# A change to a kernel

A Trainium2 kernel in Tile for eight cores. Each change is traced through the code before it is run; then its result is given, and at the end why.

## The inputs

From the reference program:

~~~python
kernel_name = 'mk_xattn_ffn_d1_seqx_r4_429465'
~~~

The reference program's inputs, by name, type and shape, before any split over the cores:

~~~text
x: bfloat16 [32, 256, 256]
ctx_1024: bfloat16 [32, 256, 256]
L0_xattn_wq: bfloat16 [256, 256]
L0_xattn_bq: bfloat16 [256]
L0_xattn_wk: bfloat16 [256, 256]
L0_xattn_bk: bfloat16 [256]
L0_xattn_wv: bfloat16 [256, 256]
L0_xattn_bv: bfloat16 [256]
L0_xattn_wo: bfloat16 [256, 256]
L0_xattn_bo: bfloat16 [256]
L0_ffn_Wg: bfloat16 [8, 256]
L0_ffn_W1: bfloat16 [8, 512, 256]
L0_ffn_b1: bfloat16 [8, 512]
L0_ffn_A1: bfloat16 [8, 16, 256]
L0_ffn_B1: bfloat16 [8, 512, 16]
L0_ffn_W2: bfloat16 [8, 256, 512]
L0_ffn_b2: bfloat16 [8, 256]
L0_ffn_A2: bfloat16 [8, 16, 512]
L0_ffn_B2: bfloat16 [8, 256, 16]
L0_ffn_W3: bfloat16 [8, 512, 256]
L0_ffn_b3: bfloat16 [8, 512]
L0_ffn_A3: bfloat16 [8, 16, 256]
L0_ffn_B3: bfloat16 [8, 512, 16]
~~~

## The kernel

This version passes the check below. Parts that the changes do not touch are left out, as marked.

~~~python
import numpy as np
import concourse.bass as bass
import concourse.tile as tile
from concourse import mybir
from contextlib import ExitStack
BF = mybir.dt.bfloat16
FP = mybir.dt.float16
F32 = mybir.dt.float32
I32 = mybir.dt.int32
U32 = mybir.dt.uint32
ALU = mybir.AluOpType
ACTF = mybir.ActivationFunctionType
AX = mybir.AxisListType.X
G8 = ("core_a", "core_b", "hbm")
GROUPS = [list(range(8))]
SAFE_BOUND = 70.0
def input_shard_spec():
    spec = {"x": (G8, None, None), "ctx_1024": (G8, None, None)}
    for n in ("W1", "A1", "B1", "W2", "A2", "B2", "W3", "A3", "B3"):
        spec["L0_ffn_" + n] = (G8, None, None)
    for n in ("b1", "b3"):
# ... lines 22 to 40 stand in the diff
    xin, cin = ins["x"], ins["ctx_1024"]
    A = {k[len("L0_xattn_"):]: v for k, v in ins.items() if k.startswith("L0_xattn_")}
# ... lines 43 to 49 stand in the diff
        cp = es.enter_context(tc.sbuf_pool(name="const", bufs=1))
        wp = es.enter_context(tc.sbuf_pool(name="wall", bufs=1))
        ld_cm = tc.sbuf_pool(name="ld", bufs=1)
        ld = ld_cm.__enter__()
        wqT = cp.tile([128, 2, 16, 32], FP, name="wqT")
        wkT = cp.tile([128, 2, 16, 32], BF, name="wkT")
        va = cp.tile([128, NB, 2, 16, 17], BF, name="va")
        warm = ld.tile([128, 512], BF, name="warm")
        nc.vector.memset(warm[:], 0.0)
# ... lines 59 to 65 stand in the diff
        xr = xin.rearrange("b (i p) d -> p (b i) d", p=128)
        cr = cin.rearrange("b (i p) d -> p (b i) d", p=128)
        bqc = ld.tile([128, 2], BF, name="bqc")
        nc.sync.dma_start(out=x_sb[:, 0:4, :], in_=xr[:, 0:4, :])
        nc.scalar.dma_start(out=cst[:], in_=const_d[:, :])
        nc.gpsimd.dma_start(out=bqc[:], in_=A["bq"].rearrange("(c p) -> p c", p=128))
        nc.sync.dma_start(out=wn["wk"][:], in_=A["wk"].rearrange("(c p) d -> p c d", p=128))
# ... lines 73 to 77 left out
        bvc = cp.tile([128, 2], BF, name="bvc")
        nc.gpsimd.dma_start(out=bvc[:], in_=A["bv"].rearrange("(c p) -> p c", p=128))
        bor = cp.tile([1, 256], BF, name="bor")
        nc.gpsimd.dma_start(out=bor[:], in_=A["bo"].rearrange("(o d) -> o d", o=1))
        wgn = cp.tile([8, 256], BF, name="wgn")
        nc.gpsimd.dma_start(out=wgn[:], in_=M["Wg"][:, :])
        w1n = ld.tile([128, 4, 256], BF, name="w1n")
        w3n = ld.tile([128, 4, 256], BF, name="w3n")
        w2n = ld.tile([128, 2, 512], BF, name="w2n")
# ... lines 87 to 91 left out
        for k, n in (("B1", 4), ("B3", 4), ("B2", 2)):
            bn[k] = ld.tile([128, n, 16], BF, name="n_" + k)
            nc.sync.dma_start(out=bn[k][:], in_=M[k].rearrange("e (c p) r -> p (e c) r", p=128))
        an = {}
        for k in ("A1", "A3"):
            an[k] = ld.tile([16, 256], BF, name="n_" + k)
            nc.sync.dma_start(out=an[k][:], in_=M[k].rearrange("e r d -> (e r) d"))
        an["A2"] = ld.tile([16, 512], BF, name="n_A2")
        nc.sync.dma_start(out=an["A2"][:], in_=M["A2"].rearrange("e r h -> (e r) h"))
        bcol = {}
        for k in ("b1", "b3"):
            bcol[k] = ld.tile([128, 4], BF, name="n_" + k)
# ... lines 104 to 119 stand in the diff
        idh = cp.tile([128, 128], FP, name="idh")
        onesr = cp.tile([1, 128], BF, name="onesr")
        neghalf = cp.tile([128, 8], F32, name="neghalf")
        nc.gpsimd.memset(onesr[:], 1.0)
        nc.gpsimd.memset(neghalf[:], -0.5)
        nc.vector.tensor_copy(idh[:], idf)
        nc.vector.tensor_copy(idb[:], idf)
        wvT = cp.tile([128, 2, 256], BF, name="wvT")
        woT = cp.tile([128, 2, 256], BF, name="woT")
        wgT = cp.tile([128, 2, 8], FP, name="wgT")
        bop = cp.tile([128, 256], F32, name="bop")
        wall = wp.tile([128, 8, 3072], FP, name="wall")
        wmine = wp.tile([128, 3072], FP, name="wmine")
        qT = cp.tile([128, NB, 4, 256], FP, name="qT")
        kT = cp.tile([128, NB, 4, 256], FP, name="kT")
        xres = cp.tile([128, 8, 256], F32, name="xres")
        x2 = cp.tile([128, 8, 256], F32, name="x2")
# ... lines 137 to 144 stand in the diff
        nc.gpsimd.memset(onesb[:], 1.0)
        nc.vector.tensor_copy(triub[:], cst[:, 133:261])
        nc.vector.tensor_copy(trib[:], cst[0:8, 272:288])
        iota8 = cst[:, 264:272]
        def ln_stats(wk, src, nm):
            st = wk.tile([128, 2, 6], F32, name="st" + nm, tag="st")
            mv = wk.tile([128, 2, 2], F32, name="mv" + nm, tag="mv")
# ... lines 152 to 156 left out
            nc.gpsimd.tensor_scalar(rs[:], mv[:, :, 1], 1e-5, None, ALU.add)
            nc.gpsimd.tensor_tensor(rs[:], rs[:], neghalf[:, 0:2], ALU.pow)
            return mv, rs
        def ln_norm(src, dst, mv, rs):
            for i in range(2):
                nc.vector.tensor_scalar(dst[:, i, :], src[:, i, :], mv[:, i, 0:1], rs[:, i:i + 1], ALU.subtract, ALU.mult)
            nc.vector.memset(dst[:, :, 255:256], 1.0)
        safe = cp.tile([1, 1], I32, name="safe")
        with tc.psum_pool(name="p0", bufs=1) as pp, tc.sbuf_pool(name="s0", bufs=2) as wk, tc.manual_schedule():
            wps = pp.tile([128, 512], F32, name="wps", tag="nq", bufs=1)
            for _ in range(9):
                nc.tensor.matmul(wps[:], lhsT=warm[:, 0:128], rhs=warm[:], start=True, stop=True)
            wqf = ld.tile([128, 2, 256], FP, name="wqf")
            wql = cp.tile([128, 2], F32, name="wql")
            def wtrans(k, dst, src, dt, idn):
                t_ps = pp.tile([128, 2, 256], dt, name="t_ps", tag="t", bufs=2)
# ... lines 173 to 175 left out
                if k in ("wq", "wk"):
                    for dc in range(2):
                        o_ = dst[:, dc, :, 0:16]
                        i_ = t_ps[:, dc, :].rearrange("p (h r) -> p h r", r=16)
                        if k == "wk":
                            nc.scalar.copy(o_, i_)
                        else:
                            nc.vector.tensor_scalar(o_, i_, 0.25, None, ALU.mult)
                else:
                    nc.vector.tensor_copy(dst[:], t_ps[:])
            xv = [x_sb[:, 2 * b:2 * b + 2, :] for b in range(NB)]
# ... lines 187 to 189 left out
            def d_norm(b):
                xns[b] = wk.tile([128, 2, 256], FP, name="xn")
                ln_norm(xv[b], xns[b], *lns[b])
            def trans_c(b):
                cb = c_sb[:, 2 * b:2 * b + 2, :]
                cTs[b] = wk.tile([128, 2, 256], BF, name="cT")
                t2 = pp.tile([128, 2, 256], BF, name="t2", tag="t", bufs=2)
                for i in range(2):
                    for dc in range(2):
                        nc.tensor.transpose(t2[:, dc, i * 128:(i + 1) * 128], cb[:, i, dc * 128:(dc + 1) * 128], idb[:])
                nc.scalar.copy(cTs[b][:], t2[:])
            def trans_x(b):
                xnTs[b] = wk.tile([128, 2, 256], FP, name="xnT")
                t1 = pp.tile([128, 2, 256], FP, name="t1", tag="t", bufs=2)
                for i in range(2):
                    for dc in range(2):
                        nc.tensor.transpose(t1[:, dc, i * 128:(i + 1) * 128], xns[b][:, i, dc * 128:(dc + 1) * 128], idh[:])
                nc.vector.tensor_copy(xnTs[b][:], t1[:])
            def proj(b, w_, s_, d_):
                for gp in range(2):
                    pj = pp.tile([128, 2, 256], F32, name="pj", tag="pj", bufs=4)
                    for k in range(2):
                        g = gp * 2 + k
                        for dc in range(2):
                            nc.tensor.matmul(pj[:, k, :],
                                             lhsT=w_[:, dc, 4 * g:4 * g + 4, :].rearrange("p h r -> p (h r)"),
                                             rhs=s_[:, dc, :], start=(dc == 0), stop=(dc == 1))
                    if d_ is kT:
                        nc.scalar.activation(d_[:, b, 2 * gp:2 * gp + 2, :], pj[:], ACTF.Identity, bias=kaug)
                    else:
                        nc.scalar.copy(d_[:, b, 2 * gp:2 * gp + 2, :], pj[:])
            def proj_v(b):
                pv = pp.tile([128, 2, 256], F32, name="pv", tag="pj", bufs=4)
                for tt in range(2):
                    for dc in range(2):
                        nc.tensor.matmul(pv[:, tt, :], lhsT=cTs[b][:, dc, tt * 128:(tt + 1) * 128], rhs=wvT[:, dc, :],
                                         start=(dc == 0), stop=(dc == 1))
                nc.vector.tensor_copy(va[:, b, :, :, 0:16], pv[:].rearrange("p t (h r) -> p t h r", r=16))
            nsq = pp.tile([128, 2, NB, 2, 16], F32, name="nsq", tag="nq", bufs=1)
            sqs = {}
            def square(b, j):
                t = (qT, kT)[j]
                sqs[b, j] = wk.tile([128, 4, 256], BF, name="sq%d" % j, bufs=NB)
                (nc.gpsimd if j and b < 2 else nc.vector).tensor_tensor(sqs[b, j][:], t[:, b], t[:, b], ALU.mult)
# ... lines 234 to 258 left out
            def w_acc(wi, dc):
                wf, af, bt = bts[wi]
                acc = pp.tile([128, 512], F32, name="acc", tag="pj", bufs=4)
                nc.tensor.matmul(acc[:], lhsT=af[:, dc * 128:(dc + 1) * 128], rhs=bt[:], start=True, stop=False,
                                 skip_group_check=True)
# ... lines 264 to 274 left out
            def w2_acc(hp):
                bt2 = bts[2]
                acc = pp.tile([128, 512], F32, name="acc2", tag="pj", bufs=4)
                for k in range(2):
# ... lines 279 to 281 left out
                    for dc in range(2):
                        nc.tensor.matmul(acc[:, k * 256 + dc * 128:k * 256 + (dc + 1) * 128],
                                         lhsT=w2n[:, dc, hc * 128:(hc + 1) * 128], rhs=idb[:],
                                         start=False, stop=(k == 1 and dc == 1), skip_group_check=True)
                nc.scalar.copy(wmine[:, 2048 + hp * 512:2048 + (hp + 1) * 512], acc[:])
            def out_weights():
                wtrans("wo", woT, wn["wo"], BF, idb)
                bvr = wk.tile([128, 2, 128], BF, name="bvr", bufs=1)
                nc.vector.tensor_copy(bvr[:], bvc[:].unsqueeze(2).to_broadcast([128, 2, 128]))
                bo_ps = pp.tile([128, 256], F32, name="bo_ps", tag="nq2", bufs=1)
# ... lines 292 to 295 left out
                wgf = wk.tile([8, 256], FP, name="wgf", bufs=1)
                wgl = wk.tile([8, 1], F32, name="wgl", bufs=1)
                nc.vector.tensor_copy(wgl[:], wgn[:, 255:256])
                nc.vector.tensor_scalar(wgf[:], wgn[:], wgl[:, 0:1], None, ALU.subtract)
                g_ps = pp.tile([128, 2, 8], FP, name="g_ps", tag="t", bufs=2)
                for dc in range(2):
                    nc.tensor.transpose(g_ps[:, dc, :], wgf[:, dc * 128:(dc + 1) * 128], idh[0:8, 0:8])
# ... lines 303 to 305 left out
            for c in range(2):
                nc.vector.tensor_scalar(wqf[:, c, :], wn["wq"][:, c, :], wql[:, c:c + 1], None, ALU.subtract)
            nc.vector.tensor_copy(wqf[:, :, 255], bqc[:])
            wtrans("wk", wkT, wn["wk"], BF, idb)
# ... lines 310 to 312 left out
            wtrans("wq", wqT, wqf, FP, idh)
            wtrans("wv", wvT, wn["wv"], BF, idb)
            proj(0, wkT, cTs[0], kT)
            for b in range(NB):
                trans_x(b)
                if b + 1 < NB:
# ... lines 319 to 322 left out
                proj(b, wqT, xnTs[b], qT)
                if b + 2 < NB:
# ... lines 325 to 329 left out
                if b + 1 < NB:
                    proj(b + 1, wkT, cTs[b + 1], kT)
            for b in range(NB):
# ... lines 333 to 335 left out
            nc.vector.reduce_max(nm2[:], nsq[:].rearrange("p j b s h -> p j (b s h)"), axis=AX)
            nt_ = pp.tile([1, 2, 128], F32, name="nt_", tag="nq2", bufs=1)
# ... lines 338 to 340 left out
            nc.vector.reduce_max(nm1[:], nt_[:], axis=AX)
            bmx = wk.tile([1, 1], F32, name="bmx")
            nc.vector.tensor_tensor(bmx[:], nm1[:, 0:1], nm1[:, 1:2], ALU.mult)
            nc.vector.tensor_scalar(safe[:], bmx[:], SAFE_BOUND * SAFE_BOUND, None, ALU.is_le)
# ... lines 345 to 352 left out
            for hp in range(2):
                w2_acc(hp)
        ld_cm.__exit__(None, None, None)
        sv = nc.values_load(safe[0:1, 0:1], min_val=0, max_val=1)
        with tc.If(sv < 1, preferred_fallthrough_block=False):
            with tc.psum_pool(name="pm", bufs=2) as pp, tc.sbuf_pool(name="sm", bufs=2) as wk:
                for b in range(NB):
                    for sc in range(2):
                        m = wk.tile([128, 4, 4], F32, name="m")
                        for g in range(4):
                            s_ps = pp.tile([128, 4, 512], F32, name="ms", bufs=1)
                            for hh in range(4):
                                nc.tensor.matmul(s_ps[:, hh, 0:256],
                                                 lhsT=qT[32 * hh:32 * hh + 32, b, g, sc * 128:(sc + 1) * 128],
                                                 rhs=kT[32 * hh:32 * hh + 32, b, g, :], start=True, stop=True)
                            nc.vector.reduce_max(m[:, g, :], s_ps[:, :, 0:256], axis=AX)
                        mz = wk.tile([128, 4, 4, 32], FP, name="mz")
                        nc.vector.memset(mz[:], 0.0)
                        nc.vector.tensor_scalar(mz[:, :, :, 16], m[:], -1.0, None, ALU.mult)
                        mt = pp.tile([128, 4, 128], FP, name="mt")
                        for g in range(4):
                            nc.tensor.transpose(mt[:, g, :], mz[:, g, :, :].rearrange("p h r -> p (h r)"), idh[:])
                        q_ = qT[:, b, :, sc * 128:(sc + 1) * 128]
                        nc.vector.tensor_tensor(q_, q_, mt[:], ALU.add)
# ... lines 377 to 386 stand in the diff
        (wrecv,) = cc.sems
        winc = []
        out_r = out.rearrange("(r b) (i p) d -> b p r i d", r=8, p=128)
# ... lines 390 to 395 stand in the diff
            def at(u, f, *a):
                todo.setdefault(u, []).append((f, a))
            st_, gTs = {}, {}
            def p_tr(b):
                oT = wk.tile([128, 2, 256], FP, name="oT")
                t3 = pp.tile([128, 2, 256], FP, name="t3", tag="mm", bufs=2)
                for dc in range(2):
                    for i in range(2):
                        nc.tensor.transpose(t3[:, dc, i * 128:(i + 1) * 128], st_[b][:, i, dc * 128:(dc + 1) * 128], idh[:])
                nc.vector.tensor_copy(oT[:], t3[:])
                st_[b] = oT
            def p_out(b):
                oT = st_[b]
                po = pp.tile([128, 2, 256], F32, name="po", tag="mm", bufs=2)
                for sc in range(2):
                    for dc in range(2):
                        nc.tensor.matmul(po[:, sc, :], lhsT=oT[:, dc, sc * 128:(sc + 1) * 128], rhs=woT[:, dc, :],
                                         start=(dc == 0), stop=(dc == 1))
                x2b = x2[:, 2 * b:2 * b + 2, :]
                nc.vector.tensor_tensor(x2b, po[:], xres[:, 2 * b:2 * b + 2, :], ALU.add)
                zb = z[:, 2 * b:2 * b + 2, :]
                ln_norm(x2b, zb, *ln_stats(wk, x2b, "b"))
            def p_zt(b):
                zb = z[:, 2 * b:2 * b + 2, :]
                zT = wk.tile([128, 2, 256], FP, name="zT")
                t4 = pp.tile([128, 2, 256], FP, name="t4", tag="mm", bufs=2)
                for i in range(2):
                    for dc in range(2):
                        nc.tensor.transpose(t4[:, dc, i * 128:(i + 1) * 128], zb[:, i, dc * 128:(dc + 1) * 128], idh[:])
                nc.vector.tensor_copy(zT[:], t4[:])
                st_[b] = zT
            def p_lg(b):
                zT = st_[b]
                lg = pp.tile([128, 2, 8], F32, name="lg", tag="mm", bufs=2)
                for i in range(2):
                    for dc in range(2):
                        nc.tensor.matmul(lg[:, i, :], lhsT=zT[:, dc, i * 128:(i + 1) * 128], rhs=wgT[:, dc, :],
# ... lines 433 to 436 left out
                ix = wk.tile([128, 2, 8], U32, name="ix")
# ... lines 438 to 443 left out
                ohb = oh[:, 2 * b:2 * b + 2, :, :]
                nc.vector.tensor_tensor(ohb, iota8.unsqueeze(1).unsqueeze(1).to_broadcast([128, 2, 2, 8]),
                                        ixf[:].unsqueeze(3).to_broadcast([128, 2, 2, 8]), ALU.is_equal)
                nc.vector.tensor_tensor(mask[:, 2 * b:2 * b + 2, :], ohb[:, :, 0, :], ohb[:, :, 1, :], ALU.add)
                dd = wk.tile([128, 2], F32, name="dd")
                nc.vector.tensor_tensor(dd[:], mx[:, :, 0], mx[:, :, 1], ALU.subtract)
                st_[b] = dd
# ... lines 451 to 470 stand in the diff
                nc.vector.tensor_scalar(wb[:, :, 0], th[:], 0.5, 0.5, ALU.mult, ALU.add)
                nc.vector.tensor_scalar(wb[:, :, 1], th[:], -0.5, 0.5, ALU.mult, ALU.add)
                gp = wk.tile([128, 2, 2, 8], F32, name="gp")
                nc.gpsimd.tensor_tensor(gp[:], oh[:, 2 * b:2 * b + 2], wb.unsqueeze(3).to_broadcast([128, 2, 2, 8]), ALU.mult)
                nc.gpsimd.tensor_tensor(gates[:, 2 * b:2 * b + 2, :], gp[:, :, 0, :], gp[:, :, 1, :], ALU.add)
            def p_b2a(b):
                gT_ps = pp.tile([8, 256], F32, name="gT_ps", tag="mm", bufs=2)
                for i in range(2):
                    nc.tensor.transpose(gT_ps[:, i * 128:(i + 1) * 128], gates[:, 2 * b + i, :], idf)
                gTs[b] = wk.tile([8, 256], BF, name="gT")
                nc.vector.tensor_copy(gTs[b][:], gT_ps[:])
            def p_b2b(b):
                b_ps = pp.tile([128, 2, 256], F32, name="b_ps", tag="mm", bufs=2)
                for i in range(2):
                    nc.tensor.matmul(b_ps[:, i, :], lhsT=gTs[b][:, i * 128:(i + 1) * 128], rhs=b2n[:], start=True, stop=True)
# ... lines 486 to 579 stand in the diff
                for v in (u,):
                    b, hp = v // 8, v % 8
                    hq = hp // 4
                    if hp % 4 == 0:
                        o_ps[0] = pp.tile([128, 2, 8, 17], F32, name="o", tag="o", bufs=2)
                    pT = pTs.pop(v)
                    for j in range(2):
# ... lines 587 to 593 stand in the diff
                            st_[b] = wk.tile([128, 2, 256], FP, name="osb")
                        rc = wk.tile([128, 2, 8], F32, name="rc", tag="rc")
                        nc.vector.reciprocal(rc[:], o_ps[0][:, :, :, 16])
                        nc.vector.tensor_tensor(st_[b][:, :, hq * 128:(hq + 1) * 128].rearrange("p s (h r) -> p s h r", r=16),
                                                o_ps[0][:, :, :, 0:16],
# ... lines 599 to 683 stand in the diff
                    inc = cc.remote_dma_broadcast_einops(every[:], ob[:].rearrange("p i d -> p (i d)"), remote_sem=recv,
                                                         repeat="R p f -> S p R f")
# ... lines 686 to 703 stand in the diff
~~~

## The check

Each version is built for the chip and then run in the instruction-level simulator with its race detector on. The run must end, and the outputs must be finite and agree with the reference within bounds. A version can fail by a data race, a semaphore race, a deadlock, NaN or inf, wrong values, a read of memory that it has not written, or a refusal by the build. The simulator fills memory that was never written with NaN and refuses most reads of bytes that still belong to an earlier tile. Tile gives a tile its slot at its first write; tiles of one tag take their slots in the order in which the code first writes them, while other ready work may be reordered; a deadlock over slots is found when the kernel is built. The race detector takes semaphore waits and drains, with what follows from them, as order. Queue order serves between TensorE's matmuls and transposes, except in the row-tile case below; on another engine it does not order a compute instruction's write after an earlier compute instruction's read, whatever the distance. It also counts as data races, when nothing orders them, two engines on one PSUM bank and 32-partition quadrant, reads included; two matmuls from different row tiles of one tiling mode into one bank and quadrant; and two Pool instructions in which different Q7 cores both read or both write the same 16 partitions, the cores being counted from each operand's start partition. A wait on an engine's compute instruction covers its earlier compute instructions. Most reads of SBUF or PSUM bytes last written under another tensor's name are refused, padding included.

## Change 1, to the kernel above

~~~diff
--- before.py
+++ after.py
@@ -22,19 +22,19 @@
         spec["L0_ffn_" + n] = (G8, None)
     return spec
 def make_consts():
-    c = np.zeros((128, 440), np.float32)
+    c = np.zeros((128, 600), np.float32)
     c[:, 0:128] = np.eye(128)
     c[16::32, 128] = 1.0
     for h in range(4):
         c[32 * h:32 * h + 16, 129 + h] = 1.0
-        c[32 * h:32 * h + 32, 408 + h] = 1.0
     c[:, 133:261] = np.triu(np.ones((128, 128)), 1)
     c[:, 264:272] = np.arange(8)
     c[0:8, 272:280] = np.triu(np.ones((8, 8)), 1)
     c[0:8, 280:288] = np.triu(np.ones((8, 8)), 0)
-    c[:, 288:408] = np.repeat(np.arange(15), 8)
-    c[:, 416:424] = 512 * np.arange(8)
-    c[:, 424:439] = 128 * np.arange(15)
+    c[:, 288:320] = 64 * np.arange(32)
+    c[:, 320:328] = 128 * np.arange(8) + np.arange(128)[:, None]
+    c[:, 344:600] = np.repeat(np.arange(32), 8)
+    c[:, 328:336] = 768 * np.arange(8)
     return c
 def kernel(tc, ins, outs):
     nc = tc.nc
@@ -43,7 +43,8 @@
     M = {k[len("L0_ffn_"):]: v for k, v in ins.items() if k.startswith("L0_ffn_")}
     out = outs[0]
     NB = 4
-    NT = 15
+    NP = (16, 8)
+    QS = (range(0, 6), range(6, 8))
     const_d = nc.inline_tensor(make_consts(), name="const_c")
     es = ExitStack()
     with es:
@@ -59,7 +60,7 @@
         nc.vector.memset(wkT[:], 0.0)
         nc.vector.memset(wqT[:], 0.0)
         nc.vector.memset(va[:, :, :, :, 16:17], 1.0)
-        cst = cp.tile([128, 440], F32, name="cst")
+        cst = cp.tile([128, 600], F32, name="cst")
         x_sb = cp.tile([128, 8, 256], BF, name="x_sb")
         c_sb = ld.tile([128, 8, 256], BF, name="c_sb")
         wn = {k: ld.tile([128, 2, 256], BF, name="n_" + k) for k in ("wq", "wk", "wv", "wo")}
@@ -104,16 +105,15 @@
             nc.sync.dma_start(out=bcol[k][:], in_=M[k].rearrange("e (c p) -> p (e c)", p=128))
         b2n = cp.tile([8, 256], BF, name="b2n")
         nc.sync.dma_start(out=b2n[:], in_=M["b2"][:, :])
-        zd = [tc.dram_tile([4096, 256], FP, name="zd%d" % h) for h in range(2)]
-        yd = [tc.dram_tile([NT * 128, 256], BF, name="yd%d" % h) for h in range(2)]
+        zd = tc.dram_tile([6144, 256], FP, name="zd")
+        yd = tc.dram_tile([2048, 256], BF, name="yd")
         zero = cp.tile([128, 256], FP, name="zero")
         nc.vector.memset(zero[:], 0.0)
         for h in range(2):
-            nc.sync.dma_start(out=zd[h][:].rearrange("(t p) d -> p t d", p=128),
-                              in_=zero[:].unsqueeze(1).to_broadcast([128, 32, 256]))
+            nc.sync.dma_start(out=zd[h * 3072:(h + 1) * 3072, :].rearrange("(t p) d -> p t d", p=128),
+                              in_=zero[:].unsqueeze(1).to_broadcast([128, 24, 256]))
         idf = cst[:, 0:128]
         kaug = cst[:, 128:129]
-        hmask = cst[:, 408:412]
         blk = cp.tile([128, 4], BF, name="blk")
         nc.vector.tensor_copy(blk[:], cst[:, 129:133])
         idb = cp.tile([128, 128], BF, name="idb")
@@ -137,8 +137,10 @@
         z = cp.tile([128, 8, 256], FP, name="z")
         gates = cp.tile([128, 8, 8], F32, name="gates")
         wts = cp.tile([128, 8, 2], F32, name="wts")
-        pos = cp.tile([128, 8, 2], U32, name="pos")
-        posz = cp.tile([128, 8, 2], U32, name="posz")
+        pos = cp.tile([128, 6, 2], U32, name="pos")
+        posz = cp.tile([128, 6, 2], U32, name="posz")
+        posf = cp.tile([128, 2, 2], F32, name="posf")
+        iotaf = cp.tile([128, 1024], FP, name="iotaf")
         triub = cp.tile([128, 128], BF, name="triub")
         onesb = cp.tile([128, 128], BF, name="onesb")
         trib = cp.tile([8, 16], BF, name="trib")
@@ -377,10 +379,9 @@
         oh = cp.tile([128, 8, 2, 8], F32, name="oh")
         mask = cp.tile([128, 8, 8], BF, name="mask")
         rks = cp.tile([128, 8, 8], F32, name="rks")
-        trow = [cp.tile([1, NT], I32, name="trow%d" % h) for h in range(2)]
-        texp = [cp.tile([1, NT], I32, name="texp%d" % h) for h in range(2)]
-        ntot = [cp.tile([1, 1], I32, name="ntot%d" % h) for h in range(2)]
-        scat = [[], []]
+        trow = cp.tile([1, 32], I32, name="trow")
+        texp = [cp.tile([1, 2 * NP[h]], I32, name="texp%d" % h) for h in range(2)]
+        scat = []
         SYNC = mybir.DependencyInfo(mybir.DependencyClass.Sync, mybir.DependencyReason.DATA)
         cc_cm = tc.collective(replica_groups=GROUPS, shared_outs=[wall[:]], sems=1)
         cc = cc_cm.__enter__()
@@ -390,6 +391,9 @@
         with tc.psum_pool(name="apsum", bufs=1) as pp, tc.sbuf_pool(name="awork", bufs=2) as wk, tc.manual_schedule():
             todo = {}
             winc.append(cc.remote_dma_broadcast_einops(wall[:], wmine[:], remote_sem=wrecv, repeat="R p f -> S p R f"))
+            iot = wk.tile([128, 1024], I32, name="iot", bufs=1)
+            nc.gpsimd.iota(iot[:], pattern=[[1, 1024]], base=0, channel_multiplier=0)
+            nc.gpsimd.tensor_copy(iotaf[:], iot[:])
             for b in range(NB):
                 nc.gpsimd.tensor_tensor(xres[:, 2 * b:2 * b + 2, :], x_sb[:, 2 * b:2 * b + 2, :],
                                         bop[:].unsqueeze(1).to_broadcast([128, 2, 256]), ALU.add)
@@ -451,20 +455,21 @@
             def p_rank(b):
                 dd = st_[b]
                 rk = pp.tile([128, 2, 8], F32, name="rk", tag="mm", bufs=2)
-                q0 = (b // 2) * 4
+                q0 = QS[b // 3][0]
                 for i in range(2):
                     q = 2 * b + i
                     nc.tensor.matmul(rk[:, i, :], lhsT=triub[:], rhs=mask[:, q, :], start=True, stop=(q == q0))
                     for qq in range(q0, q):
                         nc.tensor.matmul(rk[:, i, :], lhsT=onesb[:], rhs=mask[:, qq, :], start=False, stop=(qq == q - 1))
                 nc.vector.tensor_copy(rks[:, 2 * b:2 * b + 2, :], rk[:])
-                rz = wk.tile([128, 2, 8], F32, name="rz")
-                nc.vector.tensor_tensor(rz[:], rk[:], cst[:, 416:424].unsqueeze(1).to_broadcast([128, 2, 8]), ALU.add)
-                pz = wk.tile([128, 2, 2, 8], F32, name="pz")
-                nc.vector.tensor_tensor(pz[:], oh[:, 2 * b:2 * b + 2], rz[:].unsqueeze(2).to_broadcast([128, 2, 2, 8]), ALU.mult)
-                pzf = wk.tile([128, 2, 2], F32, name="pzf")
-                nc.vector.reduce_sum(pzf[:], pz[:], axis=AX)
-                nc.vector.tensor_copy(posz[:, 2 * b:2 * b + 2, :], pzf[:])
+                if b < 3:
+                    rz = wk.tile([128, 2, 8], F32, name="rz")
+                    nc.vector.tensor_tensor(rz[:], rk[:], cst[:, 328:336].unsqueeze(1).to_broadcast([128, 2, 8]), ALU.add)
+                    pz = wk.tile([128, 2, 2, 8], F32, name="pz")
+                    nc.vector.tensor_tensor(pz[:], oh[:, 2 * b:2 * b + 2], rz[:].unsqueeze(2).to_broadcast([128, 2, 2, 8]), ALU.mult)
+                    pzf = wk.tile([128, 2, 2], F32, name="pzf")
+                    nc.vector.reduce_sum(pzf[:], pz[:], axis=AX)
+                    nc.vector.tensor_copy(posz[:, 2 * b:2 * b + 2, :], pzf[:])
                 th = wk.tile([128, 2], F32, name="th")
                 nc.scalar.activation(th[:], dd[:], ACTF.Tanh, scale=0.5)
                 wb = wts[:, 2 * b:2 * b + 2, :]
@@ -486,94 +491,123 @@
                 nc.vector.tensor_tensor(x2[:, 2 * b:2 * b + 2, :], x2[:, 2 * b:2 * b + 2, :], b_ps[:], ALU.add)
             def p_cnt(h):
                 cn = pp.tile([8, 1], F32, name="cn", tag="mm", bufs=2)
-                for q in range(4):
-                    nc.tensor.matmul(cn[:], lhsT=mask[:, 4 * h + q, :], rhs=onesb[:, 0:1], start=(q == 0), stop=(q == 3))
+                for q in QS[h]:
+                    nc.tensor.matmul(cn[:], lhsT=mask[:, q, :], rhs=onesb[:, 0:1], start=(q == QS[h][0]), stop=(q == QS[h][-1]))
                 ni = wk.tile([8, 1], I32, name="ni")
-                nc.vector.tensor_scalar(ni[:], cn[:], 127.0, None, ALU.add)
-                nc.vector.tensor_scalar(ni[:], ni[:], 7, None, ALU.logical_shift_right)
+                nc.vector.tensor_scalar(ni[:], cn[:], 63.0, None, ALU.add)
+                nc.vector.tensor_scalar(ni[:], ni[:], 6, None, ALU.logical_shift_right)
                 nb = wk.tile([8, 128], BF, name="nb")
                 nc.vector.tensor_copy(nb[:], ni[:].to_broadcast([8, 128]))
                 st_["n", h] = nb
             def p_pos(h):
                 nb = st_["n", h]
+                q0, nq, nt = QS[h][0], len(QS[h]), 2 * NP[h]
                 bs = pp.tile([128, 16], F32, name="bs", tag="mm", bufs=2)
                 nc.tensor.matmul(bs[:], lhsT=nb[:], rhs=trib[:], start=True, stop=True)
                 bse = wk.tile([128, 16], F32, name="bse")
                 nc.vector.tensor_copy(bse[:], bs[:])
-                rb = wk.tile([128, 4, 8], F32, name="rb")
-                nc.vector.scalar_tensor_tensor(rb[:], bse[:, 0:8].unsqueeze(1).to_broadcast([128, 4, 8]), 128.0,
-                                               rks[:, 4 * h:4 * h + 4, :], ALU.mult, ALU.add)
-                pr = wk.tile([128, 4, 2, 8], F32, name="pr")
-                nc.vector.tensor_tensor(pr[:], oh[:, 4 * h:4 * h + 4], rb[:].unsqueeze(2).to_broadcast([128, 4, 2, 8]), ALU.mult)
-                pf = wk.tile([128, 4, 2], F32, name="pf")
-                nc.vector.reduce_sum(pf[:], pr[:], axis=AX)
-                nc.vector.tensor_copy(pos[:, 4 * h:4 * h + 4, :], pf[:])
-                te = wk.tile([1, NT, 8], F32, name="te")
-                nc.vector.tensor_tensor(te[:], bse[0:1, 8:16].unsqueeze(1).to_broadcast([1, NT, 8]),
-                                        cst[0:1, 288:408].rearrange("p (t e) -> p t e", e=8), ALU.is_le)
-                tf = wk.tile([1, NT], F32, name="tf")
+                te = wk.tile([1, nt, 8], F32, name="te%d" % h, bufs=1)
+                nc.vector.tensor_tensor(te[:], bse[0:1, 8:16].unsqueeze(1).to_broadcast([1, nt, 8]),
+                                        cst[0:1, 344:344 + 8 * nt].rearrange("p (t e) -> p t e", e=8), ALU.is_le)
+                tf = wk.tile([1, nt], F32, name="tf%d" % h, bufs=1)
                 nc.vector.reduce_sum(tf[:], te[:], axis=AX)
                 nc.vector.tensor_scalar(tf[:], tf[:], 7.0, None, ALU.min)
                 nc.vector.tensor_copy(texp[h][:], tf[:])
-                nt8 = wk.tile([1, 8], F32, name="nt8")
-                nc.vector.tensor_tensor(nt8[:], bse[0:1, 8:16], bse[0:1, 0:8], ALU.subtract)
-                nc.vector.tensor_tensor(te[:], te[:], nt8[:].unsqueeze(1).to_broadcast([1, NT, 8]), ALU.mult)
-                tx = wk.tile([1, NT], F32, name="tx")
-                nc.vector.reduce_sum(tx[:], te[:], axis=AX)
-                nc.vector.scalar_tensor_tensor(tx[:], tx[:], -128.0, cst[0:1, 424:439], ALU.mult, ALU.add)
-                nc.vector.scalar_tensor_tensor(tx[:], tf[:], 512.0, tx[:], ALU.mult, ALU.add)
-                nc.vector.tensor_scalar(trow[h][:], tx[:], 3968.0, None, ALU.min)
-                nc.vector.tensor_copy(ntot[h][:], bse[0:1, 15:16])
-            def p_scat(h, q):
+                if h == 0:
+                    nt8 = wk.tile([1, 8], F32, name="nt8")
+                    nc.vector.tensor_tensor(nt8[:], bse[0:1, 8:16], bse[0:1, 0:8], ALU.subtract)
+                    nc.vector.tensor_tensor(te[:], te[:], nt8[:].unsqueeze(1).to_broadcast([1, nt, 8]), ALU.mult)
+                    tx = wk.tile([1, nt], F32, name="tx")
+                    nc.vector.reduce_sum(tx[:], te[:], axis=AX)
+                    nc.vector.scalar_tensor_tensor(tx[:], tx[:], -64.0, cst[0:1, 288:320], ALU.mult, ALU.add)
+                    nc.vector.scalar_tensor_tensor(tx[:], tf[:], 768.0, tx[:], ALU.mult, ALU.add)
+                    nc.vector.tensor_scalar(trow[:], tx[:], 6080.0, None, ALU.min)
+                rb = wk.tile([128, nq, 8], F32, name="rb%d" % h, bufs=1)
+                nc.vector.scalar_tensor_tensor(rb[:], bse[:, 0:8].unsqueeze(1).to_broadcast([128, nq, 8]), 64.0,
+                                               rks[:, q0:q0 + nq, :], ALU.mult, ALU.add)
+                pr = wk.tile([128, nq, 2, 8], F32, name="pr%d" % h, bufs=1)
+                nc.vector.tensor_tensor(pr[:], oh[:, q0:q0 + nq], rb[:].unsqueeze(2).to_broadcast([128, nq, 2, 8]), ALU.mult)
+                if h == 0:
+                    pf = wk.tile([128, 6, 2], F32, name="pf")
+                    nc.vector.reduce_sum(pf[:], pr[:], axis=AX)
+                    nc.vector.tensor_copy(pos[:], pf[:])
+                else:
+                    nc.vector.reduce_sum(posf[:], pr[:], axis=AX)
+            def p_scat(q):
                 for k in range(2):
                     ins_ = nc.gpsimd.indirect_dma_start(
-                        out=zd[h][:, :], out_offset=bass.IndirectOffsetOnAxis(ap=posz[:, 4 * h + q, k:k + 1], axis=0),
-                        in_=z[:, 4 * h + q, :], in_offset=None)
-                    key = "scatter%d" % h
+                        out=zd[:, :], out_offset=bass.IndirectOffsetOnAxis(ap=posz[:, q, k:k + 1], axis=0),
+                        in_=z[:, q, :], in_offset=None)
+                    key = "scatter"
                     tc.declare_no_dep(ins_.ins, group=key, reason="routed rows have slots of their own")
                     tc.add_to_no_dep_group(key, ins_.ins)
-                    scat[h].append(ins_.ins)
+                    scat.append(ins_.ins)
+            pg = cp.tile([128, 2, 1024], FP, name="pg")
+            pwT = cp.tile([128, 8, 256], FP, name="pwT")
+            def p_gat(i):
+                nc.vector.tensor_scalar(pg[:, i, :], iotaf[:], posf[:, i, 0:1], None, ALU.is_equal)
+                nc.vector.scalar_tensor_tensor(pg[:, i, :], iotaf[:], posf[:, i, 1:2], pg[:, i, :], ALU.is_equal, ALU.add)
+            def p_bca():
+                cb = wk.tile([128, 2, 2, 2, 128], FP, name="cb", bufs=1)
+                nc.vector.tensor_copy(cb[:, 0], posf[:].unsqueeze(3).to_broadcast([128, 2, 2, 128]))
+                nc.vector.tensor_copy(cb[:, 1], wts[:, 6:8, :].unsqueeze(3).to_broadcast([128, 2, 2, 128]))
+                st_["cb"] = cb
+            def p_bcb(j):
+                cb = st_["cb"]
+                bp = pp.tile([128, 2, 256], F32, name="bp", tag="mm", bufs=2)
+                for i in range(2):
+                    for k in range(2):
+                        nc.tensor.matmul(bp[:, k, i * 128:(i + 1) * 128], lhsT=cb[:, j, i, k, :], rhs=idh[:], start=True, stop=True)
+                bcs = wk.tile([128, 2, 256], FP, name="bcs%d" % j, bufs=1)
+                nc.scalar.copy(bcs[:], bp[:])
+                st_["bc", j] = bcs
+            def p_pw(p):
+                w2_ = wk.tile([128, 2, 256], FP, name="w2_")
+                nc.vector.scalar_tensor_tensor(w2_[:], st_["bc", 0][:], cst[:, 320 + p:321 + p], st_["bc", 1][:],
+                                               ALU.is_equal, ALU.mult)
+                nc.vector.tensor_tensor(pwT[:, p, :], w2_[:, 0, :], w2_[:, 1, :], ALU.add)
             for b in range(NB):
                 u0 = 8 * b + 8
-                d = (0, 1, 5, 6, 8, 9, 10, 12) if b < 3 else (0, 1, 2, 3, 4, 5, 6, 7)
+                d = (0, 1, 4, 5, 6, 7, 8, 9) if b < 3 else (0, 1, 3, 4, 6, 7, 8, 9)
                 at(u0 + d[0], p_tr, b)
                 at(u0 + d[1], p_out, b)
                 at(u0 + d[2], p_zt, b)
                 at(u0 + d[3], p_lg, b)
                 at(u0 + d[4], p_rank, b)
-                for i in range(2):
-                    at(u0 + d[4], p_scat, b // 2, 2 * (b % 2) + i)
-                if b % 2:
-                    at(u0 + d[5], p_cnt, b // 2)
-                    at(u0 + d[7], p_pos, b // 2)
+                if b < 3:
+                    for i in range(2):
+                        at(u0 + d[4], p_scat, 2 * b + i)
+                if b >= 2:
+                    at(u0 + d[5], p_cnt, b - 2)
+                    at(u0 + d[7], p_pos, b - 2)
                 at(u0 + d[6], p_b2a, b)
                 at(u0 + d[7], p_b2b, b)
+            uB = 8 * NB + 10
+            at(uB, p_gat, 0)
+            at(uB, p_bca)
+            at(uB + 1, p_gat, 1)
+            at(uB + 1, p_bcb, 0)
+            at(uB + 1, p_bcb, 1)
+            for p in range(8):
+                at(uB + 2 + p // 2, p_pw, p)
             NU = NB * 8
             osbs = {}
             o_ps = {}
             pTs = {}
-            qm = wk.tile([128, 2, 4, 4, 256], FP, name="qm", bufs=1)
-            def q_mask(b, j):
-                nc.vector.tensor_scalar(qm[:, b % 2, j], qT[:, b], hmask[:, j:j + 1], None, ALU.mult)
-            for j in range(4):
-                for b in range(1, NB):
-                    at(8 * b - 5 + j, q_mask, b, j)
             def scores(u):
                 if True:
                     b, hp = u // 8, u % 8
                     s_ps = pp.tile([128, 2, 2, 256], F32, name="s_ps", tag="s", bufs=2)
                     pT = wk.tile([128, 2, 2, 256], BF, name="pT", tag="pT", bufs=3)
                     pTs[u] = pT
-                    g, j0 = hp // 2, 2 * (hp % 2)
                     for tt in range(2):
-                        nc.tensor.matmul(s_ps[:, tt], lhsT=kT[:, b, g, tt * 128:(tt + 1) * 128],
-                                         rhs=qm[:, b % 2, j0:j0 + 2, g, :], start=True, stop=True)
+                        for j in range(2):
+                            h = hp * 2 + j
+                            g, hh = h // 4, h % 4
+                            nc.tensor.matmul(s_ps[:, j, tt, :], lhsT=kT[32 * hh:32 * hh + 32, b, g, tt * 128:(tt + 1) * 128],
+                                             rhs=qT[32 * hh:32 * hh + 32, b, g, :], start=True, stop=True)
                     nc.scalar.activation(pT[:], s_ps[:], ACTF.Exp)
-            q_mask(0, 0)
-            q_mask(0, 1)
             scores(0)
-            q_mask(0, 2)
-            q_mask(0, 3)
             for u in range(NU):
                 if u + 1 < NU:
                     scores(u + 1)
@@ -587,7 +621,7 @@
                         hl = (hp % 4) * 2 + j
                         for sc in range(2):
                             for tt in range(2):
-                                nc.tensor.matmul(o_ps[0][:, sc, hl, :], lhsT=pT[:, tt, j, sc * 128:(sc + 1) * 128],
+                                nc.tensor.matmul(o_ps[0][:, sc, hl, :], lhsT=pT[:, j, tt, sc * 128:(sc + 1) * 128],
                                                  rhs=va[:, b, tt, hq * 8 + hl, :], start=(tt == 0), stop=(tt == 1))
                     if hp % 4 == 3:
                         if hq == 0:
@@ -599,85 +633,118 @@
                                                 rc[:].unsqueeze(3).to_broadcast([128, 2, 8, 16]), ALU.mult)
                 for f, a in todo.get(u, ()):
                     f(*a)
-            def load_tiles(h):
-                zg = wk.tile([128, NT, 256], FP, name="zg%d" % h, bufs=1)
-                _, rv = nc.values_load_multi_w_load_instructions(
-                    trow[h][0:1, 0:NT], engines=[mybir.EngineType.SP], min_val=0, max_val=3968,
-                    skip_runtime_bounds_check_because="clamped to 3968 by the router")
-                for t in range(NT):
-                    ld = nc.sync.dma_start(out=zg[:, t, :], in_=zd[h][bass.ds(rv[t], 128), :])
-                    for s_ in scat[h]:
-                        tc.add_manual_dep(ld.ins, s_.name, SYNC, reason="rows of every scatter")
+            def load_tiles():
+                zg = wk.tile([128, 16, 256], FP, name="zg", bufs=1)
+                for c in range(0, 32, 8):
+                    _, rv = nc.values_load_multi_w_load_instructions(
+                        trow[0:1, c:c + 8], engines=[mybir.EngineType.SP], min_val=0, max_val=6080,
+                        skip_runtime_bounds_check_because="clamped to 6080 by the router")
+                    for t in range(c, c + 8):
+                        o_ = 64 * (t % 2)
+                        ld = nc.sync.dma_start(out=zg[o_:o_ + 64, t // 2, :], in_=zd[bass.ds(rv[t - c], 64), :])
+                        for s_ in scat:
+                            tc.add_manual_dep(ld.ins, s_.name, SYNC, reason="rows of every scatter")
                 return zg
-            def expert_tiles(h, zg, t0, t1, step):
-                zT, gs, gT = {}, {}, {}
-                _, ev = nc.values_load_multi_w_load_instructions(
-                    texp[h][0:1, t0:t1], engines=[mybir.EngineType.PE], min_val=0, max_val=7,
-                    skip_runtime_bounds_check_because="clamped to 7 by the router")
-                def s0(t):
-                    tz = pp.tile([128, 2, 128], FP, name="tz", tag="mm", bufs=2)
-                    for dc in range(2):
-                        nc.tensor.transpose(tz[:, dc, :], zg[:, t, dc * 128:(dc + 1) * 128], idh[:])
-                    zT[t] = wk.tile([128, 2, 128], FP, name="zTt", tag="zTt", bufs=3)
-                    nc.scalar.copy(zT[t][:], tz[:])
-                def s1(t):
-                    hh = pp.tile([128, 2, 512], F32, name="hh", tag="s", bufs=2)
+            def expert_pairs(h, step):
+                zT, gT, yT, yr = {}, {}, {}, {}
+                ev = {}
+                n = NP[h]
+                def regs(c):
+                    _, v = nc.values_load_multi_w_load_instructions(
+                        texp[h][0:1, 8 * c:8 * c + 8], engines=[mybir.EngineType.PE], min_val=0, max_val=7,
+                        skip_runtime_bounds_check_because="clamped to 7 by the router")
+                    for j in range(8):
+                        ev[8 * c + j] = v[j]
+                def w_(t, o):
+                    return wall[:, bass.ds(ev[t], 1), o:o + 128].rearrange("p o f -> p (o f)")
+                def s0(i):
+                    zT[i] = wk.tile([128, 2, 128], FP, name="zTt", tag="zTt", bufs=3)
+                    if h == 0:
+                        tz = pp.tile([128, 2, 128], FP, name="tz", tag="mm", bufs=2)
+                        for dc in range(2):
+                            nc.tensor.transpose(tz[:, dc, :], zgs[0][:, i, dc * 128:(dc + 1) * 128], idh[:])
+                    else:
+                        tz = pp.tile([128, 2, 128], F32, name="tzb", tag="mm", bufs=2)
+                        for dc in range(2):
+                            for q in range(2):
+                                nc.tensor.matmul(tz[:, dc, :], lhsT=z[:, 6 + q, dc * 128:(dc + 1) * 128],
+                                                 rhs=pg[:, q, i * 128:(i + 1) * 128], start=(q == 0), stop=(q == 1))
+                    nc.scalar.copy(zT[i][:], tz[:])
+                def s1(i):
+                    hh = pp.tile([128, 2, 4, 128], F32, name="hh", tag="s", bufs=2)
                     for wi in range(2):
+                        for k in range(2):
+                            for m in range(4):
+                                for dc in range(2):
+                                    nc.tensor.matmul(hh[:, wi, m, k * 64:(k + 1) * 64],
+                                                     lhsT=w_(2 * i + k, wi * 1024 + dc * 512 + m * 128),
+                                                     rhs=zT[i][:, dc, k * 64:(k + 1) * 64],
+                                                     start=(dc == 0), stop=(dc == 1))
+                    sl = wk.tile([128, 4, 128], BF, name="sl", tag="sl")
+                    nc.scalar.activation(sl[:], hh[:, 0], ACTF.Silu)
+                    gT[i] = wk.tile([128, 4, 128], FP, name="gTt", tag="gTt")
+                    nc.vector.tensor_tensor(gT[i][:], sl[:], hh[:, 1], ALU.mult)
+                def s2(i):
+                    y = pp.tile([128, 2, 128], F32, name="y", tag="mm" if h else "o", bufs=2)
+                    for k in range(2):
                         for dc in range(2):
-                            o_ = wi * 1024 + dc * 512
-                            nc.tensor.matmul(hh[:, wi, :], lhsT=zT[t][:, dc, :],
-                                             rhs=wall[:, bass.ds(ev[t - t0], 1), o_:o_ + 512].rearrange("p o f -> p (o f)"),
-                                             start=(dc == 0), stop=(dc == 1))
-                    sl = wk.tile([128, 512], BF, name="sl", tag="sl")
-                    nc.scalar.activation(sl[:], hh[:, 0, :], ACTF.Silu)
-                    gs[t] = wk.tile([128, 512], BF, name="gg", tag="gg")
-                    nc.vector.tensor_tensor(gs[t][:], sl[:], hh[:, 1, :], ALU.mult)
-                def s2(t):
-                    tg = pp.tile([128, 4, 128], BF, name="tg", tag="mm", bufs=2)
-                    for c in range(4):
-                        nc.tensor.transpose(tg[:, c, :], gs[t][:, c * 128:(c + 1) * 128], idb[:])
-                    gT[t] = wk.tile([128, 4, 128], BF, name="gTt", tag="gTt")
-                    nc.vector.tensor_copy(gT[t][:], tg[:])
-                def s3(t):
-                    y = pp.tile([128, 256], F32, name="y", tag="o", bufs=2)
-                    for c in range(4):
-                        o_ = 2048 + c * 256
-                        nc.tensor.matmul(y[:], lhsT=gT[t][:, c, :],
-                                         rhs=wall[:, bass.ds(ev[t - t0], 1), o_:o_ + 256].rearrange("p o f -> p (o f)"),
-                                         start=(c == 0), stop=(c == 3))
-                    yb = wk.tile([128, 256], BF, name="yb", tag="yb", bufs=3)
-                    nc.scalar.copy(yb[:], y[:])
-                    nc.sync.dma_start(out=yd[h][t * 128:(t + 1) * 128, :], in_=yb[:])
-                s0(t0)
-                if t0 + 1 < t1:
-                    s0(t0 + 1)
-                for i in range(t0, t1 + 2):
-                    if i < t1:
+                            for m in range(4):
+                                nc.tensor.matmul(y[:, dc, k * 64:(k + 1) * 64],
+                                                 lhsT=w_(2 * i + k, 2048 + m * 256 + dc * 128),
+                                                 rhs=gT[i][:, m, k * 64:(k + 1) * 64], start=(m == 0), stop=(m == 3))
+                    yT[i] = wk.tile([128, 2, 128], FP, name="yTt", tag="yTt")
+                    nc.vector.tensor_copy(yT[i][:], y[:])
+                def s3(i):
+                    ty = pp.tile([128, 256], FP, name="ty", tag="mm", bufs=2)
+                    for dc in range(2):
+                        nc.tensor.transpose(ty[:, dc * 128:(dc + 1) * 128], yT[i][:, dc, :], idh[:])
+                    yr[i] = wk.tile([128, 256], FP if h else BF, name="yb%d" % h, tag="yb%d" % h, bufs=3)
+                    nc.scalar.copy(yr[i][:], ty[:])
+                    if h == 0:
+                        nc.sync.dma_start(out=yd[i * 128:(i + 1) * 128, :], in_=yr[i][:])
+                def s4(i):
+                    if i == 0:
+                        st_["acc"] = pp.tile([128, 2, 256], F32, name="acc", tag="o", bufs=2)
+                    for q in range(2):
+                        nc.tensor.matmul(st_["acc"][:, q, :], lhsT=pwT[:, i, q * 128:(q + 1) * 128], rhs=yr[i][:],
+                                         start=(i == 0 and q == 0), stop=(i == n - 1), skip_group_check=True)
+                regs(0)
+                s0(0)
+                s0(1)
+                for i in range(0, n + 3):
+                    if i < n:
                         s1(i)
-                    if t0 <= i - 2:
+                    if i + 2 < n:
+                        s0(i + 2)
+                    if 0 <= i - 2 < n:
                         s3(i - 2)
-                    if i + 2 < t1:
-                        s0(i + 2)
-                    if t0 <= i - 1 < t1:
+                    if 0 <= i - 1 < n:
                         s2(i - 1)
-                    for f, a in todo.get(step + i - t0, ()):
+                    if h and 0 <= i - 3:
+                        s4(i - 3)
+                    if i % 4 == 2 and 2 * i + 4 < 2 * n:
+                        regs(i // 4 + 1)
+                    for f, a in todo.get(step + i, ()):
                         f(*a)
             ygs = {}
             def c_gather(b):
-                yg = wk.tile([128, 2, 2, 256], BF, name="yg", tag="yg", bufs=2)
+                yg = wk.tile([128, 2, 2, 256], BF, name="yg", tag="yg", bufs=3)
                 for i in range(2):
                     for k in range(2):
                         nc.gpsimd.indirect_dma_start(
-                            out=yg[:, i, k, :], out_offset=None, in_=yd[b // 2][:, :],
+                            out=yg[:, i, k, :], out_offset=None, in_=yd[:, :],
                             in_offset=bass.IndirectOffsetOnAxis(ap=pos[:, 2 * b + i, k:k + 1], axis=0))
                 ygs[b] = yg
             def c_out(b):
-                yg = ygs[b]
                 ob = wk.tile([128, 2, 256], BF, name="ob", tag="ob")
-                for i in range(2):
-                    q = 2 * b + i
-                    nc.vector.scalar_tensor_tensor(x2[:, q, :], yg[:, i, 0, :], wts[:, q, 0:1], x2[:, q, :], ALU.mult, ALU.add)
-                    nc.vector.scalar_tensor_tensor(ob[:, i, :], yg[:, i, 1, :], wts[:, q, 1:2], x2[:, q, :], ALU.mult, ALU.add)
+                if b == 3:
+                    nc.vector.tensor_tensor(ob[:], st_["acc"][:], x2[:, 6:8, :], ALU.add)
+                else:
+                    yg = ygs[b]
+                    for i in range(2):
+                        q = 2 * b + i
+                        nc.vector.scalar_tensor_tensor(x2[:, q, :], yg[:, i, 0, :], wts[:, q, 0:1], x2[:, q, :], ALU.mult, ALU.add)
+                        nc.vector.scalar_tensor_tensor(ob[:, i, :], yg[:, i, 1, :], wts[:, q, 1:2], x2[:, q, :], ALU.mult, ALU.add)
                 every = wk.tile([128, 8, 512], BF, name="every", tag="every", bufs=2)
                 with tc.collective(replica_groups=GROUPS, shared_outs=[every[:]], sems=1) as cc:
                     (recv,) = cc.sems
@@ -686,18 +753,16 @@
                     cc.wait_inc(recv, inc, acquire=[every[:]])
                 for i in range(2):
                     nc.sync.dma_start(out=out_r[b, :, :, i, :], in_=every[:, :, i * 256:(i + 1) * 256])
-            at(NU + 10, lambda: zgs.append(load_tiles(1)))
-            SB = NU + NT + 2
+            SB = NU + NP[0] + 3
             at(SB + 1, c_gather, 0)
-            at(SB + 3, c_gather, 1)
-            at(SB + 6, c_out, 0)
-            at(SB + 9, c_out, 1)
-            zgs = [load_tiles(0)]
+            at(SB + 1, c_gather, 1)
+            at(SB + 1, c_gather, 2)
+            at(SB + 5, c_out, 0)
+            at(SB + 7, c_out, 1)
+            at(SB + 10, c_out, 2)
+            zgs = [load_tiles()]
             cc.wait_inc(wrecv, winc[0], acquire=[wall[:]])
             cc_cm.__exit__(None, None, None)
-            expert_tiles(0, zgs[0], 0, NT, NU)
-            expert_tiles(1, zgs[1], 0, NT, SB)
-            for b in (2, 3):
-                c_gather(b)
-            for b in (2, 3):
-                c_out(b)
+            expert_pairs(0, NU)
+            expert_pairs(1, SB)
+            c_out(3)
~~~

### Trace

1. Hunks in order.
 - Constants: `cst` widens from 440 to 600 columns; the head mask goes, page tables come in.
 - `NT` is replaced by `NP = (16, 8)` and `QS = (range(0, 6), range(6, 8))`.
 - `zd` becomes one [6144, 256] DRAM tile and `yd` one [2048, 256]; zeroing takes two DMAs; `hmask` goes.
 - `pos`/`posz` shrink to 6 row tiles; `posf` and `iotaf` are new.
 - `trow` becomes one [1, 32] tile, `texp` two tiles of 32 and 16, `ntot` goes, `scat` is flat.
 - Pool `iota` and a copy fill `iotaf`.
 - `p_rank`, `p_cnt`, `p_pos`, `p_scat` are regrouped as six row tiles plus two; `p_gat`, `p_bca`, `p_bcb`, `p_pw` are new.
 - The `todo` offsets `d` change; `qm` and `q_mask` go; `scores` uses 32-row operands; `pT` becomes [j, tt].
 - `load_tiles`, `expert_pairs` (tags mm, s, o), `c_gather`, `c_out` and the tail are rewritten.

2. Do the constants overlap? Columns 288:320, 320:328, 328:336 and 344:600 are disjoint, and 344 + 32*8 = 600. `cst[0:1, 344:344 + 8 * nt]` ends at 600 for nt=32 and at 472 for nt=16. `128 * np.arange(8) + np.arange(128)[:, None]` has shape (128, 8). This closes.

3. Does `zd` hold every slot? `posz` is rank + 768*e. Six row tiles of 128 tokens give rank at most 767, so the top row is 7*768+767 = 6143. The zero fill covers 2*24*128 = 6144 rows. A load of 64 rows from a start clamped to 6080 ends at 6144. In bounds.

4. Do the row-tiled scores meet in one PSUM bank? `s_ps` is [128, 2, 2, 256] F32, so index j is exactly one 2 KiB bank. At hp=0, j=0 uses hh=0 in bank 0 and j=1 uses hh=1 in bank 1; at hp=1 these are hh=2 and 3. The issue order tt0/j0, tt0/j1, tt1/j0, tt1/j1 alternates banks, and each bank sees one row tile only. The Trainium skill's PSUM page faults different row tiles in one bank and quadrant; that does not happen here. A slot returns two units later, after the `ACTF.Exp` read. `pT[:, j, tt, ...]` in the consumer matches the new layout. With `qm` gone no reader of `hmask` remains in the printed lines.

5. PSUM in the late phase: mm 2 banks, s 2*2, o 2, in all 8. `hh` at [2, 4, 128] F32 is 4 KiB, two banks. Its dc groups open and close one after another, so a later `start` clears bits of finished groups only. `acc` takes `start` once, at i=0, q=0; q=1 writes columns whose bits were cleared by that start, and overwrites. SBUF falls: `qm` gave up 16 KiB and the `zg` tiles 15 KiB, against 8 KiB for `zg` and about 14 KiB for `iot`, `iotaf`, `pg` and `pwT`, plus small tiles. Closed.

6. Who writes `trow` and `texp[0]`, and when, relative to their first read? The writer is `p_pos(0)`: `nc.vector.tensor_scalar(trow[:], tx[:], 6080.0, None, ALU.min)` and `nc.vector.tensor_copy(texp[h][:], tf[:])`. It is queued by `if b >= 2:` / `at(u0 + d[7], p_pos, b - 2)`. For h=0, b=2, so u0 = 8*2 + 8 = 24. With `d = (0, 1, 4, 5, 6, 7, 8, 9)`, d[7] = 9, hence step 33.
 By hand for b=2: `p_tr` 24, `p_out` 25, `p_zt` 28, `p_lg` 29, `p_rank` and scatters 30, `p_cnt(0)` 31, `p_b2a` 32, `p_pos(0)` 33.

7. Which loop runs step 33? The attention loop is `for u in range(NU)` with NU = 32; its last trip is u=31, and it runs `todo.get(31)`, which holds `p_cnt(0)`. Steps from 32 are taken only inside `expert_pairs` through `todo.get(step + i, ())`: step 33 comes at i=1 of `expert_pairs(0, NU)`.

8. What stands between? The tail: `zgs = [load_tiles()]`, then the wait on `wrecv`, then `expert_pairs(0, NU)`. `load_tiles` emits at once `values_load_multi_w_load_instructions(trow[0:1, c:c + 8], engines=[mybir.EngineType.SP], ...)` for c = 0, 8, 16, 24. `expert_pairs` then emits `regs(0)`, reading `texp[0][0:1, 0:8]` on PE, then `s0(0)`, `s0(1)`, the i=0 trip, and only in the i=1 trip `p_pos(0)`.
 So both tiles are read in the code before any instruction writes them.

9. Could an earlier write or the scheduler close this? `trow` is `cp.tile([1, 32], I32, name="trow")`; no memset or other writer is printed, and the declaration sits just before the attention block. Dependencies come from earlier accesses, so a read traced first gets no edge to a later write; the later write would be held behind the read. The block is also under `tc.manual_schedule()`. The manual dependencies name the scatters only, not `p_pos`. In the version before, h=0 belonged to b=1: 16 + 12 = 28, below 32, and `load_tiles(1)` at 42 followed its `p_pos` at 32 + 7 = 39. Moving group 0 to end at b=2 lost that margin. The question does not close.

10. Remaining places. `p_pos(1)` is at 32 + 9 = 41 and `p_gat`/`p_bca` at 42, so `posf` is ready; `p_pw` at 44 to 47 precedes `s4`. `regs(1)` for h=0 is at i=2, after `p_pos(0)`, so `texp[0]` columns 8 onward are written. `texp[1]` is read at SB = 51, in order. `iotaf` holds integers to 1023, exact in FP16. `c_gather` at 52 follows the last `yd` store at i=17, step 49.

11. Weighing: the score rewrite and bank use hold. The first fault met is the SP load of `trow`, whose 32 entries nothing has written, followed by the PE load of `texp[0]`; it is certain on every schedule that keeps code order. The row registers would come from unwritten bytes, so the forecast is a refused read of never-written memory, with a builder refusal of the unplaced tile as the lesser alternative.

Verdict before the run: it reads memory that it has not written, or goes out of bounds (chance of passing: 4 in 100).

### Result

The version read memory that it had not written, or went out of bounds.

~~~text
concourse.bass_interp.WorkerFailure: Worker process crashed during simulation: 1 (exit code 1), 2 (exit code 1), 3 (exit code 1), 4 (exit code 1), 5 (exit code 1), 6 (exit code 1), 7 (exit code 1), 8 (exit code 1)
Worker 1 raised RuntimeError: Attempt to read data for sbuf tensor trow_974 (id: 130) accessed memory that's uninitialized
(The other workers' errors are in this exception's `raised`, and on stderr.)
~~~

## Trying a fix

Steps 6 to 9 found it: `trow_974` is `trow`, which `load_tiles` reads before step 33 runs `p_pos(0)`; `texp[0]` is the same slip on PE. The offsets `d` for b=2 must end within 7, so that `p_pos(0)` runs by u=31.

~~~diff
--- before.py
+++ after.py
@@ -569,5 +569,5 @@
             for b in range(NB):
                 u0 = 8 * b + 8
-                d = (0, 1, 4, 5, 6, 7, 8, 9) if b < 3 else (0, 1, 3, 4, 6, 7, 8, 9)
+                d = ((0, 1, 4, 5, 6, 7, 8, 9), (0, 1, 4, 5, 6, 7, 8, 9), (0, 1, 2, 3, 4, 5, 6, 7), (0, 1, 3, 4, 6, 7, 8, 9))[b]
                 at(u0 + d[0], p_tr, b)
                 at(u0 + d[1], p_out, b)
~~~

For b=2 the stages now take steps 24 to 31 in their old order, so `trow` and `texp[0]` are written before `load_tiles()` and `regs(0)`. No tile or count is added, and each stage still follows its producer. The build already succeeded, so space is a small risk. What remains is a fault further on, in the loads, the expert pairs or the dense group of two row tiles, which the first run never reached. Chance of passing: 77 in 100.

The patched version passed the check.

The run confirms that `p_pos(0)` at step 31 comes before both early reads; the patched version was not run on a chip. The patch cures the fault, keeps both groups, and gives up the idle steps between the stages for b=2. "The offsets `d` for b=2 must end within 7" is too strong: `p_pos(0)` needs that bound, with `p_rank`, the scatters and `p_cnt(0)` also before the loads, but `p_b2a` and `p_b2b` could run later. No other printed place needs mending.

## Why change 1 failed

The deciding rule comes from the code and the message: dependencies follow the order of the code, so a reader traced first does not wait for a later writer. Before the change group 0 ended at b=1, and its `p_pos` ran inside the attention loop, ahead of the loads.

A chip would be harmed (not run): the rows loaded from `zd` would depend on stale bytes, with the bounds check skipped.

The trace in hindsight. The forecast was right. Steps 6 to 8 decided it.

Step 5 is false in "SBUF falls". Adding the printed tiles before padding gives a rise of about 1,000 bytes per partition. The three-buffer `yg`, `cb`, `bcs0`/`bcs1`, `w2_`, the second `yb` tag and `cst`, together with the tiles that step 5 counts, use up what `qm` and the second `zg` gave back. The build accepted it.

The second fault named, the early `texp[0]` read, is absent from the patched version, since the same `p_pos(0)` at 31 writes it. The result settles step 11's lesser alternative: the build did not refuse the kernel.

To carry over. When regrouping moves a producer to a later step of a software-scheduled queue, recompute its step number and compare it with the last step traced before the consumer is emitted, here the register loads in `load_tiles()` and `regs(0)`.
